# A change to a kernel

A Trainium2 kernel in raw Bass. Each change is traced through the code before it is run; then its result is given, and at the end why.

## The inputs

The reference program's inputs, by name, type and shape:

~~~text
x: float32 [4, 48, 48, 128]
L0_conv_in_proj_w: float32 [512, 128]
L0_conv_conv_w: float32 [256, 1, 3, 3]
L0_conv_conv_b: float32 [256]
L0_conv_x_proj_w: float32 [4, 40, 256]
L0_conv_dt_proj_w: float32 [4, 256, 8]
L0_conv_dt_proj_b: float32 [4, 256]
L0_conv_A_logs: float32 [1024, 16]
L0_conv_Ds: float32 [1024]
L0_conv_norm_g: float32 [256]
L0_conv_norm_b: float32 [256]
L0_conv_out_proj_w: float32 [128, 256]
L0_ffn_sigma: float32 [16]
L0_ffn_phi: float32 [4096, 16]
L0_ffn_M_u: float32 [4, 3, 128, 128]
L0_ffn_M_phi_plus: float32 [4, 16, 128, 128]
L0_ffn_M_phi_minus: float32 [4, 16, 128, 128]
L0_ffn_log_weights: float32 [4]
L0_ffn_gumbel: float32 [4]
L1_conv_fw0: float32 [128, 128, 32, 2]
L1_conv_fw1: float32 [128, 128, 32, 2]
L1_conv_w1: float32 [128, 512]
L1_conv_b1: float32 [512]
L1_conv_w2: float32 [512, 128]
L1_conv_b2: float32 [128]
L1_ffn_gate_w: float32 [64, 128]
L1_ffn_gate_b: float32 [64]
L1_ffn_weight1: float32 [64, 129, 512]
L1_ffn_weight2: float32 [64, 513, 128]
L2_conv_w_qkv: float32 [128, 384]
L2_conv_w_out: float32 [128, 128]
L2_conv_b_out: float32 [128]
L2_ffn_gate_w: float32 [64, 128]
L2_ffn_gate_b: float32 [64]
L2_ffn_weight1: float32 [64, 129, 512]
L2_ffn_weight2: float32 [64, 513, 128]
L3_conv_alpha_in: float32 [1]
L3_conv_beta_in: float32 [1]
L3_conv_W_la: float32 [128, 128]
L3_conv_b_la: float32 [128]
L3_conv_W_ga: float32 [128, 128]
L3_conv_b_ga: float32 [128]
L3_conv_W_lb: float32 [128, 128]
L3_conv_b_lb: float32 [128]
L3_conv_W_gb: float32 [128, 128]
L3_conv_b_gb: float32 [128]
L3_conv_alpha_o: float32 [1]
L3_conv_beta_o: float32 [1]
L3_conv_W_go: float32 [128, 128]
L3_conv_b_go: float32 [128]
L3_conv_W_lo: float32 [128, 128]
L3_conv_b_lo: float32 [128]
L3_ffn_router_w: float32 [128, 8]
L3_ffn_router_b: float32 [8]
L3_ffn_expert_w: float32 [8, 128, 128]
L3_ffn_expert_b: float32 [8, 128]
~~~

## The kernel

This version passes the check below. Parts that the changes do not touch are left out, as marked.

~~~python
from contextlib import ExitStack
import numpy as np
import concourse.bass as bass
from concourse import mybir
P = 128
B, H, W, C = 4, 48, 48, 128
S = H * W
T = B * S
G = T // 256
GB = G // B
HALF = S // 2
F32 = mybir.dt.float32
# ... lines 13 to 25 left out
        self.start, self.per, self.outer = self.base + self.n, per, (self.base, self.n)
# ... lines 27 to 49 left out
def layer_norm(nc, name, X, XN, eps):
    NT = 2 * G
    BY_DVE, STEP = 36, 12
# ... lines 53 to 102 left out
def norm_and_turn(nc, name, X, XN, eps, ident=None, out_of=None, stores=()):
# ... lines 104 to 106 left out
    with ExitStack() as ctx:
        def sb(n, shape):
            return ctx.enter_context(nc.sbuf_tensor(f"{name}_{n}", shape, F32))
# ... lines 110 to 112 left out
        ps = ctx.enter_context(nc.psum_tensor(name + "_ps", [P, 8, 512], F32)) if out_of is not None else None
# ... lines 114 to 124 left out
        with nc.Block() as block:
# ... lines 126 to 136 left out
            def _(dve):
                ch = Chain(dve, s["own"])
                ch.link(dve.memset(epst[:, :], eps))
                def stats(part):
                    at = slice(part * TP, (part + 1) * TP)
# ... lines 142 to 152 left out
                def scale(part):
                    at = slice(part * TP, (part + 1) * TP)
# ... lines 155 to 171 left out
            def _(act):
# ... lines 173 to 176 left out
                def root(part):
                    at = slice(part * TP, (part + 1) * TP)
# ... lines 179 to 208 left out
        ps = ctx.enter_context(nc.psum_tensor(name + "_ps", [P, 2, 512], F32))
# ... lines 210 to 252 left out
    rows = ctx.enter_context(nc.sbuf_tensor(name + "_bias", [P, total], F32R))
    ones = ctx.enter_context(nc.sbuf_tensor(name + "_ones", [P, P], F32R))
    with nc.sbuf_tensor(name + "_raw", [33, 2, total], F32) as raw, nc.sbuf_tensor(name + "_plain", [P, total], F32) as plain:
        at = [sum(widths[:i]) for i in range(len(widths))]
# ... lines 257 to 281 left out
WIN = 768
# ... lines 283 to 287 left out
def window(ap, section):
# ... lines 289 to 291 left out
    return ap.rearrange("p (h w) -> p w h", w=W)[:, n * 16:(n + 1) * 16, :]
# ... lines 293 to 298 left out
        def sb(name, shape, dt=F32):
            return ctx.enter_context(nc.sbuf_tensor("ss_" + name, shape, dt))
# ... lines 301 to 329 left out
        ps = ctx.enter_context(nc.psum_tensor("ss_ps", [P, 8, 512], F32))
# ... lines 331 to 383 left out
def project_and_convolve(nc, s, scan, b, v):
    ps, xc, y, win, wtap, XT, XTpad, xpad, rowsb, convw, convb, xpw, dsum, dtr, sz = (v[n] for n in "ps xc y win wtap XT XTpad xpad rowsb convw convb xpw dsum dtr sz".split())
    dtw, dt, dtu, ringb, ringc, rows = (v[n] for n in "dtw dt dtu ringb ringc rows".split())
# ... lines 387 to 391 left out
    def at(c):
        return slice(c * R, (c + 1) * R)
    def inside(bank):
        return ps[:, bank, 0:R].rearrange("p (h w) -> p h w", w=W)
    with nc.Block() as block:
# ... lines 397 to 409 left out
        def _(pool):
# ... lines 411 to 415 left out
            pool.tensor_copy(XTpad[:, 1:49, 1:49], XT[:, :].rearrange("p (h w) -> p h w", w=W)).then_inc(s["framed"], 1)
        @block.tensor
        def _(pe):
# ... lines 419 to 435 left out
            for c in range(ON_PE):
                if c >= 2:
                    pe.wait_ge(s["gated"], c - 1)
                for t in range(9):
                    i, j = t // 3, t % 3
                    ins = pe.matmul(ps[:, 6 + c % 2, 0:R], wtap[:, t, :], XTpad[:, 8 * c + i:8 * c + i + 8, j:j + W], start=t == 0, stop=t == 8)
# ... lines 442 to 512 left out
        def _(dve):
            ch = Chain(dve, s["conv_own"])
            for d, first in ((0, 0), (1, 8 * ON_PE)):
                dve.wait_ge(s["padded"], NCH if d == 0 else NCH + len(LATE))
                out = y[:, d, :].rearrange("p (h w) -> p h w", w=W)[:, first:H, :]
                for t in range(9):
                    i, j = t // 3, t % 3
                    tap = xpad[:, d, first + i:H + i, j:j + W]
# ... lines 521 to 530 left out
            across = rowsb[64:128, :].rearrange("p (w h) -> p h w", h=H)
            ranks = dtr[64:96, :].rearrange("p (w h) -> p h w", h=H)
            for c in range(NCH):
                dve.wait_ge(s["made"], c + 1)
                dve.tensor_copy(across[:, 8 * c:8 * c + 8, :], ps[64:128, 2 * (c % 3), 0:R].rearrange("p (h w) -> p h w", w=W)).then_inc(s["odd_kept"], 1)
                dve.wait_ge(s["even_kept"], c + 1)
                dve.tensor_copy(ranks[:, 8 * c:8 * c + 8, :], dtr[0:32, at(c)].rearrange("p (h w) -> p h w", w=W))
# ... lines 538 to 543 left out
def scan_windows(nc, s, pre, b, v):
    ps, xc, y, dtw, a_neg, zero, ident = (v[n] for n in "ps xc y dtw a_neg zero ident".split())
    drive, hid, weighed, ringb, ringc, dt, dtu, dtr, last, rows = (v[n] for n in "drive hid weighed ringb ringc dt dtu dtr last rows".split())
# ... lines 547 to 554 left out
    SIDE = 256
    side = flat[:, 1536 + WIN:1536 + WIN + SIDE]
# ... lines 557 to 580 left out
    with nc.Block() as block:
        @block.sync
        def _(sp):
            def load(ring, t, half, sem):
                k, n = SECTIONS[t // NST]
                row = 64 * (k % 2) + 32 * half + NST * (k // 2) + t % NST
# ... lines 587 to 613 left out
        def _(pe):
            def step_input(i, d, at):
                k, n = SECTIONS[i]
                weights = dtw[:, k, d * P:(d + 1) * P]
                return pe.matmul(side, weights, dtr[:, n * WIN + at:n * WIN + at + SIDE], start=True, stop=True)
            def step_sum(i, d, at):
                pe.wait_ge(s["soft"], D2 * i + d + 1)
                pe.matmul(side, ident[:, :], dt[:, i % 2, d, at:at + SIDE], start=True, stop=False, skip_group_check=True)
                return pe.matmul(side, ident[:, :], dtu[:, i % 2, d, at:at + SIDE], start=False, stop=True, skip_group_check=True)
# ... lines 623 to 627 left out
            def add_weighed(t, d, a, e):
                n = t % NST
                return pe.matmul(acc[:, d * WIN + a:d * WIN + e], ident[:, :], weighed[:, t % DEEP, d, a:e], start=n == 0 and e - a == 512, stop=n == NST - 1, skip_group_check=True)
            for t in range(STATES):
                i, n = t // NST, t % NST
                beside(t + 2)
                if 0 <= n - FIRST_Y < 3 * D2:
                    d, part = (n - FIRST_Y) // 3, (slice(0, 1), slice(1, 3), slice(3, 4))[(n - FIRST_Y) % 3]
                    for a, e, rhs in list(pieces(y[:, d, :], SECTIONS[i], d))[part]:
                        pe.matmul(acc[:, a:e], ident[:, :], rhs, start=False, stop=False, skip_group_check=True)
                pe.wait_ge(s["weighted"], t + 1)
                pe.wait_ge(s["pool_weighted"], t + 1)
                if n == 0:
# ... lines 641 to 645 left out
                    pe.matmul(ps[:, 1, :], zero[:, :], bc(zero[:, None, :], [P, 4, P]), start=True, stop=False, skip_group_check=True)
# ... lines 647 to 652 left out
        def _(act):
            def keep_step(t):
                i, stage, d, at, count = job(t)
                act.wait_ge(s["z_full"], count)
                if stage:
                    act.activation(dt[:, i % 2, d, at:at + SIDE], side, ACT.Copy).then_inc(s["z_kept"], 1)
                else:
                    act.activation(dt[:, i % 2, d, at:at + SIDE], side, ACT.Relu)
                    act.activation(dtu[:, i % 2, d, at:at + SIDE], side, ACT.Abs).then_inc(s["z_kept"], 1)
# ... lines 662 to 784 left out
def norm_gate_project(nc, s, b, v):
    ps, y, xb, over, eps, ng, nb, wout, x_out = (v[n] for n in "ps y xb over eps ng nb wout x_out".split())
# ... lines 787 to 789 left out
    def at(c):
        return slice(c * R, (c + 1) * R)
# ... lines 792 to 877 left out
ROWS_T = S // RES
# ... lines 879 to 886 left out
PART_SLOTS = tuple(TRIO * n for n in PART_TRIOS)
# ... lines 888 to 895 left out
HALF_E = C // 2
# ... lines 897 to 902 left out
        def part(name, shape, dt=F32):
# ... lines 904 to 910 left out
        ps = held.enter_context(nc.psum_tensor("fq_ps", [P, 8, 512], F32))
# ... lines 912 to 920 left out
def taps_to_bins(nc, w, x_dram, ps, U, turned, fe, fa, sign, far, far_r, mats, lags, wgt, root, taps_dram):
# ... lines 922 to 926 left out
    at = SLOTS_F * STACK + RES * NK
# ... lines 928 to 930 left out
    with ExitStack() as ctx:
        def sb(name, shape):
            return ctx.enter_context(nc.sbuf_tensor("bw_" + name, shape, F32))
# ... lines 934 to 940 left out
        with nc.Block() as block:
# ... lines 942 to 967 left out
            def _(pe):
                pe.wait_ge(s["blank"], 2)
                pe.wait_ge(s["phi_loaded"], 32)
                for kg in range(GROUPS_K):
                    for k in range(4):
                        for q in range(2):
                            ins = pe.matmul(bank(kg)[AT_IM * q:AT_IM * q + RES, k * SLOTS_F:(k + 1) * SLOTS_F], by_lag[:, :, 4 * kg + k], fa[0:ROWS_T, q, :],
                                            start=True, stop=True, skip_group_check=True)
# ... lines 976 to 978 left out
                for n in range(TRIOS):
                    if n >= 8:
                        pe.wait_ge(s["lowered"], n - 7)
                    for j in range(TRIO):
                        slot = TRIO * n + j
                        ins = pe.matmul(bank(GROUPS_K + n)[0:STACK, j * 2 * RES:(j + 1) * 2 * RES], taps[:, slot, :], fe[:, slot, :],
                                        start=True, stop=True, skip_group_check=True)
# ... lines 986 to 1013 left out
            def _(dve):
                ch = Chain(dve, s["own"])
                for rows in (slice(32, 64), slice(96, 128)):
# ... lines 1017 to 1049 left out
def to_bins(nc, w, ps, U, turned, fe, fa, mats, lags, wgt, bins_dram, mats_dram):
# ... lines 1051 to 1071 left out
    with ExitStack() as ctx:
# ... lines 1073 to 1089 left out
        with nc.Block() as block:
            @block.tensor
            def _(pe):
# ... lines 1093 to 1096 left out
                def turn(ph, cg):
                    pair, first, slots = ph // 2, PART_SLOTS[0] * (ph % 2), PART_SLOTS[ph % 2]
                    for r in range(2):
                        bank_free(turned_at(ph, cg, r))
                    for c in range(8):
                        for r in range(2):
                            rows = slice(ROWS_T * r, ROWS_T * (r + 1))
                            for q in range(2):
                                ins = pe.matmul(bank(turned_at(ph, cg, r))[AT_IM * q:AT_IM * q + RES, c * slots:(c + 1) * slots],
                                                flat[rows, RES * pair:RES * (pair + 1), 8 * cg + c], fa[rows, q, first:first + slots],
                                                start=True, stop=True, skip_group_check=True)
                            if c == 7:
                                ins.then_inc(s["made"], 1)
                def bin_slots(ph, i):
                    n = binned_at(ph, i)
                    bank_free(n)
                    for j in range(TRIO):
                        for r in range(2):
                            at = (2 * j + r) * 2 * RES
                            ins = pe.matmul(bank(n)[:, at:at + 2 * RES], ax[:, TRIO * i + j, r, :], fe[:, PART_SLOTS[0] * (ph % 2) + TRIO * i + j, :],
                                            start=True, stop=True, skip_group_check=True)
# ... lines 1118 to 1173 left out
            def _(sp):
                def store_mats(n):
                    if n:
                        sp.wait_ge(s["cut_low"], PIECES * n)
                    for i, (wide, thin) in enumerate(((mats[2], lags[2]), (mats[2], lags[2]), (mats[3], lags[3]))):
                        rows, few = slice(TAPS * i, TAPS * (i + 1)), slice(STACK + LAGS * i, STACK + LAGS * (i + 1))
# ... lines 1180 to 1203 left out
STRETCH = (4, 3, 3, 4, 3, 3, 4, 3)
PARTS_Y = tuple(a + b for a, b in zip(STRETCH[0::2], STRETCH[1::2]))
def mix_bins(nc, w, bins_dram, taps_dram, mats_dram, prod_dram, back_dram):
# ... lines 1207 to 1212 left out
    def quads_of(stretch):
        first = sum(STRETCH[:stretch])
        return range(first, first + STRETCH[stretch])
# ... lines 1216 to 1219 left out
    with ExitStack() as ctx:
        def sb(name, shape, dt=F32):
            return ctx.enter_context(nc.sbuf_tensor("mb_" + name, shape, dt))
# ... lines 1223 to 1227 left out
        ps = ctx.enter_context(nc.psum_tensor("mb_ps", [P, 8, 512], F32))
        s = Signals(nc, "mb", "blank taps_loaded bins_loaded arranged " + " ".join(f"chunk{n}" for n in range(2 * CHUNKS_H)) + " made by_act by_dve multiplied prod_act prod_dve stored0 stored1 stored2 stored3 turned_loaded inverted back_act back_dve back_stored")
        stored = [s[f"stored{y}"] for y in range(4)]
        chunk_loaded = [s[f"chunk{n}"] for n in range(2 * CHUNKS_H)]
        def load_mats(eng, n, chunk):
            part = slice(chunk * PIECE, (chunk + 1) * PIECE)
# ... lines 1234 to 1243 left out
        def keep_fills(eng, copy, sem, c, h, stretch, odd):
            for n in (4 * stretch + odd, 4 * stretch + 2 + odd):
                eng.wait_ge(s["made"], filled(c, h, n) + 1)
                if n == odd and c:
                    eng.wait_ge(s["multiplied"], 4 * (2 * c + h - 1))
                copy(*fill_part(h, n)).then_inc(sem, 1)
        def keep_products(eng, copy, sem, block_, y):
            eng.wait_ge(s["multiplied"], 4 * block_ + y + 1)
# ... lines 1252 to 1259 left out
        with nc.Block() as block:
            @block.tensor
            def _(pe):
                def fill(c, h, n):
# ... lines 1264 to 1266 left out
                    for e in range(2):
                        first = (h * HALF_E + 2 * n + e) * P
                        ins = pe.matmul(ps[:, n % 4, e * COLS:(e + 1) * COLS], mats[:, first:first + P], taps[:, c % 2, :], start=True, stop=True, skip_group_check=True)
                    ins.then_inc(s["made"], 1)
                def multiply(c, h, stretch):
# ... lines 1272 to 1279 left out
                    for q in quads_of(stretch):
                        at = (q - part_of(y)[0]) * HALF_E
                        for m in range(2):
                            for g in range(4):
                                n = 4 * q + g
                                ins = pe.matmul(ps[32 * g:32 * g + 8, 4 + y % 2, at:at + HALF_E], bins[:, c % 2, n, 1 - m:3 - m, :].rearrange("p m b -> p (m b)"),
                                                mix[:, h, 2 * n + m, :], start=m == 0, stop=m == 1, skip_group_check=True)
                    if stretch % 2:
                        ins.then_inc(s["multiplied"], 1)
                def invert(c, j):
# ... lines 1290 to 1293 left out
                    pe.matmul(ps[0:TALL, 6 + j % 2, :], fi[:, j, :], prod_t[:, j, :], start=True, stop=True, skip_group_check=True).then_inc(s["inverted"], 1)
# ... lines 1295 to 1315 left out
            def _(pool):
                for c in range(TRIOS):
                    pool.wait_ge(s["bins_loaded"], 16 * (c + 1))
                    if c >= 2:
                        pool.wait_ge(s["multiplied"], 4 * (2 * c - 2))
                    def into(m):
# ... lines 1322 to 1324 left out
                    pool.tensor_copy(into(1), source(0))
                    pool.tensor_copy(into(2), source(1))
                    pool.tensor_scalar(into(0), source(1), -1.0, None, ALU.mult).then_inc(s["arranged"], 1)
# ... lines 1328 to 1423 left out
def from_bins(nc, w, back_dram, x_dram, out_dram):
    HALF_R = RES // 2
    STEP, RING_Z = 3, 3
    STEPS = HALF_R // STEP
    with ExitStack() as ctx:
        def sb(name, shape):
            return ctx.enter_context(nc.sbuf_tensor("fb_" + name, shape, F32))
        ff, X = sb("ff", [PART_ROWS[0], 2, 32]), sb("x", [P, HALF_R, B, C])
        Z = sb("z", [PART_ROWS[0], RING_Z, 2, 2, STEP, B * C])
        ps = ctx.enter_context(nc.psum_tensor("fb_ps", [P, 8, 512], F32))
# ... lines 1434 to 1438 left out
        with nc.Block() as block:
            @block.sync
            def _(sp):
                def load(n):
                    if n >= RING_Z:
                        sp.wait_ge(s["made"], STEP * (n - RING_Z + 1))
                    for half in range(2):
                        for u in range(2):
                            first = HALF_R * u + STEP * n
                            rows = back_dram[first:first + STEP, PART_ROWS[0] * half:PART_ROWS[0] * half + PART_ROWS[half], :].rearrange("i p x -> p i x")
                            sp.dma_start(Z[0:PART_ROWS[half], n % RING_Z, half, u, :, :], rows).then_inc(s[loaded[n % RING_Z]], 16)
# ... lines 1450 to 1465 left out
            def _(pe):
                pe.wait_ge(s["fetched"], 16 * (1 + 2 * B))
                for i in range(HALF_R):
# ... lines 1469 to 1473 left out
                    for u in range(2):
                        for half in range(2):
                            first = ROWS_T * u + 32 * (1 - half)
                            ins = pe.matmul(ps[first:first + 32, i % 8, :], ff[0:PART_ROWS[half], half, :], Z[0:PART_ROWS[half], n % RING_Z, half, u, i % STEP, :], start=True, stop=True, skip_group_check=True)
# ... lines 1478 to 1485 left out
NF = H // 2 + 1
NR = B * H
PAIRS = H // 2
NW = 5
def fourier_mixer(nc, X, xn_dram, w):
    with ExitStack() as ctx:
        def sb(name, shape, dt=F32):
            return ctx.enter_context(nc.sbuf_tensor("ff_" + name, shape, dt))
# ... lines 1494 to 1498 left out
        with ExitStack() as inner:
            def part(name, shape):
                return inner.enter_context(nc.sbuf_tensor("ff_" + name, shape, F32))
            ident, dft, idft = part("ident", [P, P]), part("dft", [2 * W, 6 * NF]), part("idft", [4 * NF, 2 * W])
            weights = part("weights", [P, NF, 2, C])
            early, late = part("early", [P, 3 * NF * NR]), part("late", [P, 2 * PAIRS * 2 * C])
            spectrum = early[:, :].rearrange("c (m f r) -> c m f r", m=3, f=NF)
            modes = early[0:4 * NF, 0:6 * 4 * C].rearrange("m (u r c) -> m u r c", u=6, r=4)
            rows = late[0:2 * W, 0:2 * PAIRS * C].rearrange("w (u q c) -> w u q c", u=2, q=PAIRS)
# ... lines 1508 to 1516 left out
def transform_rows(nc, name, axis, xn_dram, dft, rows, spectrum, fw, weights, fetched):
    with ExitStack() as ctx:
        ps = ctx.enter_context(nc.psum_tensor(name + "_ps", [P, 8, 512], F32))
# ... lines 1520 to 1523 left out
        with nc.Block() as block:
            @block.sync
            def _(sp):
                def fetch(b):
                    img = xn_dram[b * S:(b + 1) * S, :]
                    for half in range(2):
                        if b >= 2:
                            sp.wait_ge(s["made"], 8 * (b - 2) + 4 + 4 * half)
                        part = slice(half * PAIRS // 2, (half + 1) * PAIRS // 2)
                        if axis == 0:
                            src = img.rearrange("(q p) c -> p q c", q=PAIRS)
                            sp.dma_start(rows[:, b % 2, part, :], src[:, part, :]).then_inc(loaded[2 * (b % 2) + half], 16)
                        else:
                            src = img.rearrange("(h u q) c -> u h q c", h=H, u=2)
                            for u in range(2):
                                sp.dma_start(rows[u * H:(u + 1) * H, b % 2, part, :], src[u, :, part, :]).then_inc(loaded[2 * (b % 2) + half], 16)
# ... lines 1540 to 1558 left out
            def _(act):
                for b in range(B):
                    for n in range(8):
                        act.wait_ge(s["made"], b * 8 + n + 1)
                        at = b * H + 6 * n
# ... lines 1564 to 1567 left out
        ps = ctx.enter_context(nc.psum_tensor(name + "_ps", [P, 8, 512], F32))
# ... lines 1569 to 1588 left out
def inverse_rows(nc, name, axis, idft, ident, mixed, modes, HT):
    GROUPS = B * PAIRS // 4
    with ExitStack() as ctx:
        ps = ctx.enter_context(nc.psum_tensor(name + "_ps", [P, 8, 512], F32))
        s = Signals(nc, name, "turned kept made added")
        with nc.Block() as block:
            @block.tensor
            def _(pe):
# ... lines 1597 to 1603 left out
                def back(g):
# ... lines 1605 to 1607 left out
                    for r in range(4):
                        ins = pe.matmul(ps[:, 4 + g % 4, r * 2 * W:(r + 1) * 2 * W], modes[:, g % 6, r, :], idft[:, :], start=True, stop=True)
# ... lines 1610 to 1624 left out
            def _(dve):
                for g in range(GROUPS):
# ... lines 1627 to 1630 left out
                    else:
                        out = HT[:, b * S:(b + 1) * S].rearrange("c (h u q) -> c q u h", h=H, u=2)[:, 4 * n:4 * n + 4, :, :]
# ... lines 1633 to 1636 left out
        def sb(name, shape):
            return ctx.enter_context(nc.sbuf_tensor("mlp_" + name, shape, F32))
# ... lines 1639 to 1641 left out
        ps = ctx.enter_context(nc.psum_tensor("mlp_ps", [P, 8, 512], F32))
# ... lines 1643 to 1682 left out
NE = 64
# ... lines 1684 to 1693 left out
        def sb(n, shape, dt=F32):
            return ctx.enter_context(nc.sbuf_tensor(f"{name}_{n}", shape, dt))
# ... lines 1696 to 1708 left out
def expert_weights(nc, name, w, X, XN, weights, ident, pooled, slots, loaded):
# ... lines 1710 to 1712 left out
    per = len(chunks) // B
    with ExitStack() as ctx:
        def sb(n, shape):
            return ctx.enter_context(nc.sbuf_tensor(f"{name}_{n}", shape, F32))
# ... lines 1717 to 1723 left out
        ps = ctx.enter_context(nc.psum_tensor(name + "_ps", [P, 8, 512], F32))
# ... lines 1725 to 1731 left out
        with nc.Block() as block:
# ... lines 1733 to 1739 left out
            def _(dve):
                ch = Chain(dve, s["own"])
                ch.link(dve.memset(eps[:, :], 1e-5))
                def stats(part):
                    at = slice(part * TP, (part + 1) * TP)
# ... lines 1745 to 1755 left out
                def scale(part):
                    at = slice(part * TP, (part + 1) * TP)
# ... lines 1758 to 1789 left out
            def _(act):
                def scale(part):
                    at = slice(part * TP, (part + 1) * TP)
# ... lines 1793 to 1795 left out
                def root(part):
                    at = slice(part * TP, (part + 1) * TP)
# ... lines 1798 to 1806 left out
                def store(i):
                    b, g, ng = chunks[i]
                    half = slice(b % 2 * NE, b % 2 * NE + NE)
                    act.wait_ge(s["made"], i + 1)
                    act.activation(weights[half, b // 2, (g - b * GB) * 256:(g - b * GB + ng) * 256], ps[half, 3 + i % 3, 0:ng * 256], ACT.Identity, bias=gate_b[half, :]).then_inc(s["stored"], 1)
# ... lines 1812 to 1830 left out
            def _(pe):
# ... lines 1832 to 1841 left out
                def gates(i):
# ... lines 1843 to 1848 left out
                for i in range(len(chunks)):
                    turn(i)
                    if i:
                        gates(i - 1)
                gates(len(chunks) - 1)
# ... lines 1854 to 1859 left out
        ps = ctx.enter_context(nc.psum_tensor(name + "_ps", [P, 8, 512], F32))
# ... lines 1861 to 1898 left out
def expert_layers(nc, name, w, pooled, outs, slots, loaded):
    NG = NE // GE
    SLOTS = len(loaded)
    with ExitStack() as ctx:
        def sb(n, shape):
            return ctx.enter_context(nc.sbuf_tensor(f"{name}_{n}", shape, F32))
        b1, flat = sb("b1", [P, NE, 4]), sb("flat", [P, 2, 512])
        pre, hid, ident = sb("pre", [P, 2, 4, GE, ROWS_E]), sb("hid", [P, 2, 4, GE, ROWS_E]), sb("ident", [P, P])
        ps = ctx.enter_context(nc.psum_tensor(name + "_ps", [P, 6, 512], F32))
        s = Signals(nc, name, "start made flat_ready turned biased hid_ready done stored")
        with nc.Block() as block:
# ... lines 1910 to 1917 left out
            def _(pe):
                def first(g):
# ... lines 1920 to 1940 left out
                first(0)
                pe.wait_ge(s["start"], 32)
                for g in range(NG + 1):
# ... lines 1944 to 1947 left out
                    if g + 1 < NG:
                        first(g + 1)
# ... lines 1950 to 1988 left out
def scatter_tokens(nc, name, w, weights, outs, X):
    with ExitStack() as ctx:
        def sb(n, shape):
            return ctx.enter_context(nc.sbuf_tensor(f"{name}_{n}", shape, F32))
        rows, b2 = sb("rows", [P, NPAIR, C]), sb("b2", [P, C])
        ps = ctx.enter_context(nc.psum_tensor(name + "_ps", [P, 8, 512], F32))
        s = Signals(nc, name, "loaded moved0 moved1 rows_ready made added")
        with nc.Block() as block:
            @block.sync
            def _(sp):
                for half in range(2):
                    sp.dma_start(b2[half * NE:half * NE + NE, :], w["b2"]).then_inc(s["loaded"], 16)
# ... lines 2001 to 2005 left out
            def _(pe):
                for i in range(NPAIR * 5):
# ... lines 2008 to 2012 left out
                    for m in range(4 if n < 4 else 2):
                        for h in range(2):
                            half = slice(h * NE, h * NE + NE)
                            ins = pe.matmul(ps[:, (2 * i + h) % 8, m * C:(m + 1) * C], tile_of(weights[half, pair, :], 4 * n + m), rows[half, pair, :], start=True, stop=True)
# ... lines 2017 to 2037 left out
        def sb(n, shape, dt=F32):
            return ctx.enter_context(nc.sbuf_tensor("at_" + n, shape, dt))
# ... lines 2040 to 2062 left out
        ps = ctx.enter_context(nc.psum_tensor("at_ps", [P, 8, 512], F32))
# ... lines 2064 to 2138 left out
def project_heads(nc, s, vv, fetched):
    ps, high, xb, qk, vn, ssq, scale, wqkv, squares = (vv[n] for n in "ps high xb qk vn ssq scale wqkv squares".split())
    R = R_ORDER
    HALF_S = S // 2
    with nc.Block() as block:
# ... lines 2144 to 2172 left out
        def _(dve):
# ... lines 2174 to 2189 left out
            lower(QUERIES, slice(0, S))
            invert(KEYS)
            ch.link(dve.tensor_scalar(high[:, KEYS, 0:HALF_S], qk[:, KEYS, 0:HALF_S], scale[:, 1:2], None, ALU.mult))
            lower(KEYS, slice(0, HALF_S))
            dve.wait_ge(s["rounded"], 1)
            lower(KEYS, slice(HALF_S, S))
def maxima_groups():
    return [(t, h, u) for t in range(NT_) for h in range(2) for u in range(NCH)]
def maxima_due(p):
    pairs = NCH * NT_ // 2
    first, last = 5, pairs - 3
    total = 2 * NT_ * NCH
    return 0 if p < first else min(total, (p - first + 1) * total // (last - first))
def pair_of_heads(nc, s, pair, build, vv, following, fetched):
    ps, packs, high, qk, top, neg, topT, ident, max_dram = (vv[n] for n in "ps packs high qk top neg topT ident max_dram".split())
    v, OT, kept, inv, probs, xb, xt_dram, added, ones_v = (vv[n] for n in "v OT kept inv probs xb xt_dram added ones_v".split())
    R = R_ORDER
    HALF_R = R // 2
# ... lines 2208 to 2216 left out
        at = (2 * build + h) * DH
        for kind, rows in ROWS.items():
# ... lines 2219 to 2221 left out
    def tiles():
        return [(2 * h + a, h, slice(HALF_R * a, HALF_R * (a + 1))) for h in range(2) for a in range(2)]
    def divide(eng, c):
        for n, h, part in tiles():
            at, rows = (2 * pair + h) * DH, slice(DH * n, DH * (n + 1))
            ins = eng.tensor_tensor(OT[at:at + DH, c * R + part.start:c * R + part.stop], kept[rows, 0, :], inv[rows, :], ALU.mult)
        ins.then_inc(s["divided"], 1)
    def divide_in_turn(pool, c):
        for n, h, part in tiles():
            at, rows = (2 * pair + h) * DH, slice(DH * n, DH * (n + 1))
# ... lines 2232 to 2237 left out
    with nc.Block() as block:
        @block.tensor
        def _(pe):
# ... lines 2241 to 2264 left out
            def apply(n):
# ... lines 2266 to 2269 left out
                for tile, h, part in tiles():
                    ins = pe.matmul(acc[DH * tile:DH * (tile + 1), 0, :], v[:, j, 2 * pair + h, :], probs[:, n % 4, h, part],
                                    start=j == 0, stop=j == NT_ - 1, skip_group_check=True)
                ins.then_inc(s["used"], 1)
            def sum_up(p):
                j = p % PAIRS_J
                pe.wait_ge(s["added"], p + 1)
                for tile, h, part in tiles():
                    ins = pe.matmul(acc[DH * tile:DH * (tile + 1), 1, :], ones_v[:, :], added[:, p % 2, h, part],
                                    start=False, stop=j == PAIRS_J - 1, skip_group_check=True)
# ... lines 2280 to 2382 left out
                sp.dma_start(max_dram, topT[0:2 * NT_, :]).then_inc(s["stored"], 16)
                sp.wait_ge(s["stored"], 16)
                sp.dma_start(packs[96:97, build, QUERIES, :, :].rearrange("a h s -> a (h s)").bitcast(F32), max_dram.rearrange("(a m) p -> a (m p)", a=1)).then_inc(s["placed"], 16)
                sp.wait_ge(s["placed"], 16)
def global_norm(nc, name, V, alpha, beta, scale, shift):
    with ExitStack() as ctx:
        def sb(n, shape):
            return ctx.enter_context(nc.sbuf_tensor(f"{name}_{n}", shape, F32))
        a, bt, sums, sq, total = sb("a", [P, 1]), sb("bt", [P, 1]), sb("sums", [P, 1]), sb("sq", [P, 4]), sb("total", [P, 1])
        mean, var, over, junk, eps = sb("mean", [P, 1]), sb("var", [P, 1]), sb("over", [P, P]), sb("junk", [P, T // 4]), sb("eps", [P, 1])
        neg = sb("neg", [P, 1])
        ps = ctx.enter_context(nc.psum_tensor(name + "_ps", [P, 2, 512], F32))
        load_all(nc, name + "_load", [(a[:, :], spread(alpha, 1)), (bt[:, :], spread(beta, 1))])
        s = Signals(nc, name, "own summed mean_ready squared total_ready var_ready rooted")
        flat = V[:, :, :, :].rearrange("p g t c -> p (g t c)")
        with nc.Block() as block:
            @block.vector
            def _(dve):
                ch = Chain(dve, s["own"])
                dve.memset(over[:, :], 1.0 / (T * C))
                dve.memset(eps[:, :], 1e-5)
                ch.link(dve.tensor_reduce(sums[:, :], flat, AX.X, ALU.add))
                dve.sem_inc(s["summed"], 1)
                dve.wait_ge(s["mean_ready"], 1)
                ch.link(dve.tensor_copy(mean[:, :], ps[:, 0, 0:1]))
                dve.tensor_scalar(neg[:, :], mean[:, :], -1.0, None, ALU.mult).then_inc(s["summed"], 1)
                dve.wait_ge(s["squared"], 4)
                dve.tensor_reduce(total[:, :], sq[:, :], AX.X, ALU.add).then_inc(s["total_ready"], 1)
                dve.wait_ge(s["var_ready"], 1)
                ch.link(dve.tensor_copy(var[:, :], ps[:, 1, 0:1]))
                dve.sem_inc(s["total_ready"], 1)
                dve.wait_ge(s["rooted"], 1)
                ch.link(dve.reciprocal(var[:, :], var[:, :]))
                ch.link(dve.tensor_tensor(scale[:, :], var[:, :], a[:, :], ALU.mult))
                ch.link(dve.scalar_tensor_tensor(shift[:, :], neg[:, :], scale[:, :], bt[:, :], ALU.mult, ALU.add))
            @block.tensor
            def _(pe):
                pe.wait_ge(s["summed"], 1)
                pe.matmul(ps[:, 0, 0:1], over[:, :], sums[:, :], start=True, stop=True).then_inc(s["mean_ready"], 1)
                pe.wait_ge(s["total_ready"], 1)
                pe.matmul(ps[:, 1, 0:1], over[:, :], total[:, :], start=True, stop=True).then_inc(s["var_ready"], 1)
            @block.scalar
            def _(act):
                act.wait_ge(s["summed"], 2)
                for n in range(4):
                    act.activation(junk[:, :], flat[:, n * (T // 4):(n + 1) * (T // 4)], ACT.Square, bias=neg[:, :], accum_out=sq[:, n:n + 1]).then_inc(s["squared"], 1)
                    act.wait_ge(s["squared"], n + 1)
                act.wait_ge(s["total_ready"], 2)
                act.activation(var[:, :], var[:, :], ACT.Sqrt, bias=eps[:, :]).then_inc(s["rooted"], 1)
        s.end()
def triangle(nc, X, k_dram, w):
    with ExitStack() as ctx:
        def sb(n, shape):
            return ctx.enter_context(nc.sbuf_tensor("tr_" + n, shape, F32))
        ident = sb("ident", [P, P])
        wab, wo = sb("wab", [P, 512]), sb("wo", [P, 2, C])
        zs, zb, ks, kb = sb("zs", [P, 1]), sb("zb", [P, 1]), sb("ks", [P, 1]), sb("kb", [P, 1])
        load_all(nc, "tr_load", [(ident[:, :], w["ident"]), (wab[:, :], w["wab"]), (wo[:, :, :], w["wo"])])
        ones, (bab, bo) = bias_rows(nc, ctx, "tr_b", [w["bab"], w["bo"]])
        ZT = sb("zt", [P, T])
        with nc.sbuf_tensor("tr_z", [P, G, 2, C], F32) as Z:
            layer_norm(nc, "tr_ln", X, Z, 1e-6)
            global_norm(nc, "tr_gz", Z, w["alpha_in"], w["beta_in"], zs, zb)
            with nc.Block() as block:
                @block.vector
                def _(dve):
                    zf = Z[:, :, :, :].rearrange("p g t c -> p (g t c)")
                    dve.tensor_scalar(zf, zf, zs[:, :], zb[:, :], ALU.mult, ALU.add)
            transpose_tokens(nc, "tr_tr", Z, lambda g: ZT[:, bass.ds(g * 256, 256)].rearrange("c (p t) -> c t p", t=2), ident)
        K = sb("k", [P, G, 2, C])
        triangle_products(nc, ZT, wab, bab, ones, k_dram, K)
        global_norm(nc, "tr_gk", K, w["alpha_o"], w["beta_o"], ks, kb)
        triangle_output(nc, ZT, K, ks, kb, wo, bo, ones, ident, X)
PAIRS = H // 2
GAP = 64
def triangle_products(nc, ZT, wab, bab, ones, k_dram, K):
    CHANNELS = C // 2
    GROUPS_C = CHANNELS // 8
    BUSY = GAP + W
    with ExitStack() as ctx:
# ... lines 2463 to 2469 stand in the diff
        def halves(bank):
# ... lines 2471 to 2476 stand in the diff
                pool.memset(zimg[:, :, W:GAP], 0.0).then_inc(s["cleared"], 1)
            @block.scalar
            def _(act):
                def stage(b):
                    if b:
                        act.wait_ge(s["projected"], b * PAIRS)
                    act.activation(zimg[:, :, 0:W], ZT[:, b * S:(b + 1) * S].rearrange("c (h w) -> c h w", h=H), ACT.Copy).then_inc(s["staged"], 1)
# ... lines 2484 to 2496 stand in the diff
                        gate(b * PAIRS + p)
                    if b + 1 < B:
                        stage(b + 1)
                    for n in range(0, GROUPS_C, 2):
                        keep(b, n)
            @block.vector
            def _(dve):
                def multiply(b, p):
                    m = b * PAIRS + p
                    dve.wait_ge(s["gated"], m + 1)
                    if b and p == 0:
# ... lines 2508 to 2519 stand in the diff
                        multiply(b, p)
                    for n in range(1, GROUPS_C, 2):
                        keep(b, n)
            @block.tensor
            def _(pe):
# ... lines 2525 to 2551 stand in the diff
                for b in range(B):
                    sp.wait_ge(s["kept_act"], (b + 1) * GROUPS_C // 2)
                    sp.wait_ge(s["kept_dve"], (b + 1) * GROUPS_C // 2)
                    for half in range(2):
                        sp.dma_start(k_dram[b * S:(b + 1) * S, CHANNELS * half:CHANNELS * (half + 1)].rearrange("(i j) c -> i j c", i=H), kimg[GAP * half:GAP * half + H, :, :]).then_inc(s[f"stored{b}"], 16)
                    sp.wait_ge(s[f"stored{b}"], 32)
                    sp.dma_start(K[:, b * GB:(b + 1) * GB, :, :], k_dram[b * S:(b + 1) * S, :].rearrange("(g p t) c -> p g t c", p=P, t=2)).then_inc(s["loaded"], 16)
                sp.wait_ge(s["loaded"], 16 * B)
        s.end()
def triangle_output(nc, ZT, K, ks, kb, wo, bo, ones, ident, X):
    with ExitStack() as ctx:
        def sb(n, shape):
            return ctx.enter_context(nc.sbuf_tensor("to_" + n, shape, F32))
        U = 4
        stage, turned, gate, prod = sb("stage", [P, U, 2, C]), sb("turned", [P, U, 2, P]), sb("gate", [P, U, 256]), sb("prod", [P, U, 256])
        ps = ctx.enter_context(nc.psum_tensor("to_ps", [P, 2 * U, 512], F32))
        s = Signals(nc, "to", "staged turned kept made gated own added")
        with nc.Block() as block:
            @block.vector
            def _(dve):
                ch = Chain(dve, s["own"])
                def scale(g):
                    if g >= U:
                        dve.wait_ge(s["turned"], g - U + 1)
                    dve.tensor_scalar(stage[:, g % U, :, :], K[:, g, :, :], ks[:, :], kb[:, :], ALU.mult, ALU.add).then_inc(s["staged"], 1)
                def add(g):
                    u = g % U
                    dve.wait_ge(s["gated"], g + 1)
                    ch.link(dve.tensor_tensor(prod[:, u, :], gate[:, u, :], ps[:, U + u, 256:512], ALU.mult))
                    out = X[:, g, :, :].rearrange("p t c -> p (t c)")
                    dve.tensor_tensor(out, out, prod[:, u, :], ALU.add).then_inc(s["added"], 1)
                for g in range(2):
                    scale(g)
                for g in range(G):
                    if g + 2 < G:
                        scale(g + 2)
                    add(g)
            @block.tensor
            def _(pe):
                def turn(g):
                    pe.wait_ge(s["staged"], g + 1)
                    if g >= U:
                        pe.wait_ge(s["kept"], g - U + 1)
                    for t in range(2):
                        ins = pe.transpose(ps[:, g % U, t * P:(t + 1) * P], stage[:, g % U, t, :], ident[:, :])
                    ins.then_inc(s["turned"], 1)
                def project(g):
                    u = g % U
                    if g >= U:
                        pe.wait_ge(s["added"], g - U + 1)
                    pe.matmul(ps[:, U + u, :], ones[:, :], bo, start=True, stop=False, skip_group_check=True)
                    for t in range(2):
                        pe.matmul(ps[:, U + u, t * C:(t + 1) * C], ZT[:, g * 256 + t:(g + 1) * 256:2], wo[:, 0, :], start=False, stop=True, skip_group_check=True)
                    pe.wait_ge(s["kept"], g + 1)
                    for t in range(2):
                        ins = pe.matmul(ps[:, U + u, (2 + t) * C:(3 + t) * C], turned[:, u, t, :], wo[:, 1, :], start=False, stop=True, skip_group_check=True)
                    ins.then_inc(s["made"], 1)
                turn(0)
                for g in range(G):
                    if g + 1 < G:
                        turn(g + 1)
                    project(g)
            @block.scalar
            def _(act):
                def keep(g):
                    act.wait_ge(s["turned"], g + 1)
                    if g >= U:
                        act.wait_ge(s["made"], g - U + 1)
                    act.activation(turned[:, g % U, :, :].rearrange("c t p -> c (t p)"), ps[:, g % U, 0:256], ACT.Copy).then_inc(s["kept"], 1)
                def gates(g):
                    act.wait_ge(s["made"], g + 1)
                    if g >= U:
                        act.wait_ge(s["added"], g - U + 1)
                    act.activation(gate[:, g % U, :], ps[:, U + g % U, 0:256], ACT.Sigmoid).then_inc(s["gated"], 1)
                keep(0)
                for g in range(G):
                    if g + 1 < G:
                        keep(g + 1)
                    gates(g)
        s.end()
NX = 8
# ... lines 2633 to 2637 left out
def top2_experts(nc, X, w):
    with ExitStack() as ctx:
        def sb(n, shape):
            return ctx.enter_context(nc.sbuf_tensor("moe_" + n, shape, F32))
# ... lines 2642 to 2644 left out
        gates = sb("gates", [P, 2 * G, NX])
# ... lines 2646 to 2650 left out
        ps = ctx.enter_context(nc.psum_tensor("moe_ps", [P, 8, 512], F32))
        logits_of_tokens(nc, ps, XT, router, router_b, ident, gates, blocks, w["eb"])
        route(nc, gates)
        mix_experts(nc, ctx, ps, X, XT, ident, gates, blocks, ew, ew_high, ew_low)
def logits_of_tokens(nc, ps, XT, router, router_b, ident, gates, blocks, eb):
    def chunks_in(n):
        return range(GROUP * n, min(GROUP * (n + 1), CHUNKS_T))
    with nc.sbuf_tensor("lg_kept", [P, GROUPS_T, CHUNK], F32) as kept:
        s = Signals(nc, "lg", "blank made kept turned gated diagonal")
        with nc.Block() as block:
            @block.tensor
            def _(pe):
                pe.wait_ge(s["blank"], 2)
                for n in range(GROUPS_T):
                    for c in chunks_in(n):
                        at = 32 * (c % GROUP)
                        ins = pe.matmul(ps[at:at + NX, n, :], router[:, :], XT[:, CHUNK * c:CHUNK * (c + 1)], start=True, stop=True, skip_group_check=True)
# ... lines 2668 to 2681 left out
            def _(dve):
                dve.memset(ps[:, 0:GROUPS_T, :], 0.0).then_inc(s["blank"], 1)
                dve.memset(blocks[:, :, :], 0.0).then_inc(s["blank"], 1)
                for n in range(GROUPS_T):
                    g = len(chunks_in(n))
                    dve.wait_ge(s["turned"], n + 1)
                    out = gates[:, 16 * n:16 * n + GROUP * g, :].rearrange("p (g t) e -> p t g e", t=GROUP)
# ... lines 2689 to 2697 left out
def mix_experts(nc, ctx, ps, X, XT, ident, gates, blocks, ew, ew_high, ew_low):
    PAIRS_T, QUADS_T = G, G // 2
    tiles = X.rearrange("p g t c -> p (g t) c")
# ... lines 2701 to 2703 left out
    sums = ctx.enter_context(nc.sbuf_tensor("moe_sums", [P, 2, 2, C], F32))
# ... lines 2705 to 2714 left out
    with nc.Block() as block:
        @block.tensor
        def _(pe):
            for n in range(GROUPS_T):
                rows = rows_in(n)
                ins = pe.transpose(ps[0:rows, n, 0:P], gates[:, 16 * n:16 * n + rows // NX, :].rearrange("p t e -> p (t e)"), ident[:, :])
                ins.then_inc(s["turned"], 1)
            pe.wait_ge(s["kept_t"], GROUPS_T)
            for i in range(QUADS_T):
# ... lines 2724 to 2726 left out
                pe.matmul(quad_bank(i), gates_t[0:rows, n, :], blocks[0:rows, 4 * (i % 4):4 * (i % 4) + 4, :].rearrange("p t c -> p (t c)"),
                          start=True, stop=True, skip_group_check=True).then_inc(s["bias_made"], 1)
# ... lines 2729 to 2742 left out
        def _(act):
# ... lines 2744 to 2746 left out
            def scale(v, t):
                act.wait_ge(s["made"], 4 * v + 2 * t + 2)
                at_least(act, s["halved"], 2 * (v - 2) + t + 1)
                for e in range(SHARE):
                    gate = gates[:, 2 * v + t, SHARE + e:SHARE + e + 1]
# ... lines 2752 to 2787 left out
        def _(dve):
            def weigh(v):
                for e in range(SHARE):
                    for t in range(2):
# ... lines 2792 to 2796 left out
                        ins = dve.scalar_tensor_tensor(out, expert_bank(v, t, 0)[:, e * C:(e + 1) * C], gates[:, 2 * v + t, e:e + 1], out, ALU.mult, ALU.add)
# ... lines 2798 to 2816 left out
def route(nc, gates):
    n = 2 * G
    with ExitStack() as ctx:
        def sb(name, shape):
            return ctx.enter_context(nc.sbuf_tensor("rt_" + name, shape, F32))
# ... lines 2822 to 2825 left out
        with nc.Block() as block:
            @block.vector
            def _(dve):
# ... lines 2829 to 2836 left out
                ch.link(dve.tensor_reduce(top[:, :], gates[:, :, :], AX.X, ALU.max))
                first_of(gates[:, :, :], top)
                ch.link(dve.tensor_copy(mask[:, :, :], equal[:, :, :]))
                ch.link(dve.scalar_tensor_tensor(rest[:, :, :], mask[:, :, :], LOWEST, gates[:, :, :], ALU.mult, ALU.add))
# ... lines 2841 to 2843 left out
                dve.tensor_tensor(gates[:, :, :], gates[:, :, :], wide(top), ALU.subtract).then_inc(s["centred"], 1)
                dve.wait_ge(s["exp_ready"], 1)
                ch.link(dve.tensor_tensor(gates[:, :, :], gates[:, :, :], mask[:, :, :], ALU.mult))
                ch.link(dve.tensor_reduce(top[:, :], gates[:, :, :], AX.X, ALU.add))
                ch.link(dve.reciprocal(top[:, :], top[:, :]))
                ch.link(dve.tensor_tensor(gates[:, :, :], gates[:, :, :], wide(top), ALU.mult))
            @block.scalar
            def _(act):
                act.wait_ge(s["centred"], 1)
                act.activation(gates[:, :, :], gates[:, :, :], ACT.Exp).then_inc(s["exp_ready"], 1)
# ... lines 2854 to 2859 left out
    x1, x2, rows, channels, maxima = scratch("x1", [T, C]), scratch("x2", [T, C]), scratch("rows", [T, C]), scratch("channels", [P, T + S]), scratch("maxima", [2 * NT_, P])
# ... lines 2861 to 2884 left out
        length, rows = around * RES, np.arange(ROWS_T >> n)
# ... lines 2886 to 2914 left out
def layout(inputs):
# ... lines 2916 to 2924 left out
    rows = [xp[(e, e + 2), DTR + NST * t:DTR + NST * (t + 1)].reshape(2 * NST, 256) for e in range(2) for t in range(2)]
# ... lines 2926 to 2952 left out
    turn = 2 * np.pi * (np.outer(np.arange(W), np.arange(NF)) % W) / W
    cos, sin = np.cos(turn), np.sin(turn)
    sin[:, [0, NF - 1]] = 0
    both = np.full(NF, 2.0)
    both[[0, NF - 1]] = 1
    stage["l1_conv"] = {
        "fw0": turned(f("fw0")[:, :, :NF], (2, 0, 3, 1), NF * P, 2 * C),
        "fw1": turned(f("fw1")[:, :, :NF], (2, 0, 3, 1), NF * P, 2 * C),
        "dft": np.kron(np.eye(2), np.concatenate([sin, cos, -sin], 1) / np.sqrt(W)).astype(np.float32),
        "idft": np.kron(np.eye(2), np.concatenate([cos * both, -sin * both], 1).T / np.sqrt(W)).astype(np.float32),
# ... lines 2963 to 2992 left out
def kernel(**inputs):
# ... lines 2994 to 3013 left out
    return result.results[0]["out"].reshape(B, H, W, C)
~~~

## The check

Each version is built for the chip and then run in the instruction-level simulator with its race detector on. The run must end, and the outputs must be finite and agree with the reference within bounds. A version can fail by a data race, a semaphore race, a deadlock, NaN or inf, wrong values, a read of memory that it has not written, or a refusal by the build. The simulator fills memory that was never written with NaN and refuses most reads of bytes that still belong to an earlier tile.

## Change 1, to the kernel above

~~~diff
--- before.py
+++ after.py
@@ -2463,7 +2463,7 @@
         def sb(name, shape):
             return ctx.enter_context(nc.sbuf_tensor("tp_" + name, shape, F32))
         zimg, gates = sb("zimg", [P, H, GAP]), sb("gates", [P, 4, 2, C])
-        ab, kimg = sb("ab", [W, 2, H, C]), sb("kimg", [BUSY, H, CHANNELS])
+        ab, kimg = sb("ab", [BUSY, 2, H, CHANNELS]), sb("kimg", [BUSY, H, CHANNELS])
         ps = ctx.enter_context(nc.psum_tensor("tp_ps", [P, 8, 512], F32))
         s = Signals(nc, "tp", "cleared blank staged projected gated multiplied made kept_act kept_dve stored0 stored1 stored2 stored3 loaded")
         flat = zimg[:, :, :].rearrange("p h w -> p (h w)")
@@ -2471,6 +2471,11 @@
             return ps[:, bank, :].rearrange("w (n m c) -> w n m c", n=2, m=2)
         def made_of(n):
             return ps[0:BUSY, 4 + n % 4, 0:8 * H].rearrange("i (c j) -> i j c", c=8)
+        def kept_at(n):
+            first = CHANNELS // 2 * (n % 2) + 8 * (n // 2)
+            return kimg[:, :, first:first + 8]
+        def of_part(ap, part):
+            return ap.rearrange("w n (s p k) -> w n s p k", s=2, p=2)[:, :, :, part, :]
         with nc.Block() as block:
             @block.gpsimd
             def _(pool):
@@ -2484,13 +2489,13 @@
                 def gate(m):
                     act.wait_ge(s["projected"], m + 1)
                     if m >= 4:
-                        act.wait_ge(s["multiplied"], 2 * (m - 3))
+                        act.wait_ge(s["multiplied"], 4 * (m - 3))
                     act.activation(gates[0:BUSY, m % 4, :, :], halves(m % 4)[0:BUSY, :, 0, :], ACT.Sigmoid).then_inc(s["gated"], 1)
                 def keep(b, n):
                     act.wait_ge(s["made"], b * GROUPS_C + n + 1)
                     if b and n == 0:
                         act.wait_ge(s[f"stored{b - 1}"], 32)
-                    act.activation(kimg[:, :, 8 * n:8 * n + 8], made_of(n), ACT.Copy).then_inc(s["kept_act"], 1)
+                    act.activation(kept_at(n), made_of(n), ACT.Copy).then_inc(s["kept_act"], 1)
                 stage(0)
                 for b in range(B):
                     for p in range(PAIRS):
@@ -2508,12 +2513,14 @@
                         dve.wait_ge(s["made"], b * GROUPS_C)
                     for half in range(2):
                         at = slice(GAP * half, GAP * half + W)
-                        dve.tensor_tensor(ab[0:W, :, 2 * p + half, :], gates[at, m % 4, :, :], halves(m % 4)[at, :, 1, :], ALU.mult).then_inc(s["multiplied"], 1)
+                        for part in range(2):
+                            into = ab[GAP * part:GAP * part + W, :, 2 * p + half, :].rearrange("w n (s k) -> w n s k", s=2)
+                            dve.tensor_tensor(into, of_part(gates[at, m % 4, :, :], part), of_part(halves(m % 4)[at, :, 1, :], part), ALU.mult).then_inc(s["multiplied"], 1)
                 def keep(b, n):
                     dve.wait_ge(s["made"], b * GROUPS_C + n + 1)
                     if b and n == 1:
                         dve.wait_ge(s[f"stored{b - 1}"], 32)
-                    dve.tensor_copy(kimg[:, :, 8 * n:8 * n + 8], made_of(n)).then_inc(s["kept_dve"], 1)
+                    dve.tensor_copy(kept_at(n), made_of(n)).then_inc(s["kept_dve"], 1)
                 dve.memset(ps[32:GAP, 4:8, :], 0.0).then_inc(s["blank"], 1)
                 for b in range(B):
                     for p in range(PAIRS):
@@ -2525,27 +2532,31 @@
                 def project(b, p):
                     m = b * PAIRS + p
                     if m >= 4:
-                        pe.wait_ge(s["multiplied"], 2 * (m - 3))
+                        pe.wait_ge(s["multiplied"], 4 * (m - 3))
                     out = ps[0:BUSY, m % 4, :]
                     pe.matmul(out, flat[:, 2 * GAP * p:2 * GAP * p + BUSY], wab[:, :], start=True, stop=False)
                     pe.matmul(out, ones[:, 0:BUSY], bab, start=False, stop=True).then_inc(s["projected"], 1)
                 def products(b, n):
                     m = b * GROUPS_C + n
                     if m >= 4:
-                        pe.wait_ge(s["kept_act"] if m % 2 == 0 else s["kept_dve"], m // 2 - 1)
+                        pe.wait_ge(s["kept_act"], m // 2 - 1)
+                        pe.wait_ge(s["kept_dve"], m // 2 - 1)
                     for c in range(8):
-                        for half in range(2):
-                            channel, at = CHANNELS * half + 8 * n + c, GAP * half
-                            ins = pe.matmul(ps[at:at + H, 4 + n % 4, c * H:(c + 1) * H], ab[0:W, 0, :, channel], ab[0:W, 1, :, channel], start=True, stop=True, skip_group_check=True)
-                    ins.then_inc(s["made"], 1)
+                        for part in range(2):
+                            rows = slice(GAP * part, GAP * part + W)
+                            for half in range(2):
+                                channel, at = CHANNELS // 2 * half + 4 * n + c, GAP * half
+                                ins = pe.matmul(ps[at:at + H, 4 + (n + part) % 4, c * H:(c + 1) * H], ab[rows, 0, :, channel], ab[rows, 1, :, channel], start=True, stop=True, skip_group_check=True)
+                            if c == 7:
+                                ins.then_inc(s["made"], 1)
                 pe.wait_ge(s["cleared"], 1)
                 pe.wait_ge(s["blank"], 1)
                 for b in range(B):
                     pe.wait_ge(s["staged"], b + 1)
                     for p in range(PAIRS):
                         project(b, p)
-                    pe.wait_ge(s["multiplied"], 2 * PAIRS * (b + 1))
-                    for n in range(GROUPS_C):
+                    pe.wait_ge(s["multiplied"], 4 * PAIRS * (b + 1))
+                    for n in range(0, GROUPS_C, 2):
                         products(b, n)
             @block.sync
             def _(sp):
~~~

### Trace

1. Hunks in order:
- `ab` goes from `[W, 2, H, C]` to `[BUSY, 2, H, CHANNELS]`, that is [48,2,48,128] to [112,2,48,64]. `kimg` [112,48,64] is unchanged.
- New helpers: `kept_at(n)` picks a slice of `kimg`, and `of_part` picks 2x32 of 128 channels.
- ACT `gate` waits on `multiplied` at `4 * (m - 3)`. ACT `keep` writes `kept_at(n)`.
- DVE `multiply` issues four ops instead of two, into partitions 0:48 and 64:112 of `ab`. DVE `keep` writes `kept_at(n)`.
- PE `project` waits at 4(m-3). `products` handles two groups per call, waits on both kept semaphores, writes banks 4+(n+part)%4 and increments `made` twice. The block wait becomes 4*PAIRS*(b+1), and the loop steps by 2.

2. Space. Old `ab` takes 2*48*128*4 = 49152 B per partition and the new one 2*48*64*4 = 24576 B. The footprint falls, so no space question arises.

3. Channel map on the write side. `of_part` splits c = 64s + 32p + k, with k in 0..31, and keeps p = part. `into` splits the 64 columns as 32s + k. Channel 64s+32*part+k therefore lies in partitions 64*part.. at column 32s+k. The shapes are [48,2,2,32] on all three operands.

4. Channel map on the read side. PE reads column `CHANNELS // 2 * half + 4 * n + c` = 32*half+4n+c, with n in 0,2,4,6 and c in 0..7. At n=0 that is k 0..7; at n=4, 16..23; at n=6, 24..31. The largest column is 32+24+7 = 63, in bounds. The true channel is 64*half + 32*part + 4n + c.

5. Channel map into `kimg`. Part 0 is group n: `first` = 8*(n//2) = 4n. Part 1 is group n+1, which is odd: `first` = 32+8*(n//2) = 32+4n. Group 1 goes to 32..39, group 6 to 24..31, group 7 to 56..63. The eight slices cover 0..63 once. Output row 64*half selects the channel half, and SP stores `kimg[GAP * half:...]` to columns 64*half onward. Column 32*part+4n+c is the true channel within its half, so the map closes.

6. Are the DVE operands legal? `gates` is the only SBUF tensor input; the other is in PSUM, so neither the two-PSUM-input rule nor the different-quadrant hang with two SBUF inputs applies. Starts are 0 or 64 with 48 partitions. Free dims are n, s, k: the PSUM operand has steps 256, 64, 1, which do not merge. The Trainium skill's page on DVE scalar operands gives the tensor_tensor layout as three 3-D patterns, and its SBUF page carries partitions in a separate channel count, so three free dims fit. No step crosses partitions. Output start differs from input start for half != part; the old line also did that for half 1, moving 64 to 0, and the present lanes merely add 0 to 64. This is the same start-partition shift in the other direction, with 0 and 64 both quadrant starts; the skill lists only a hold, not a fault, when starts change.

7. PE operands. `ab[rows, 0, :, channel]` has 48 partitions from 0 or 64 and 48 elements at step 64. Output is 48 partitions from 0 or 64, 48 columns, at most 8*48 = 384 fp32, inside one bank. Row starts 0 and 64 with K=48 fit a 64-row tile, and the output start chooses column tile 0 or 64.

8. Can two row tiles write one PSUM bank at once? Part 0 (rows 0..47) and part 1 (rows 64..111) alternate and may overlap in the array. The Trainium skill's PSUM page reports that writes from different row tiles of one tiling mode into one bank x quadrant collide. Part 0 goes to bank 4+n%4 with n even: banks 4, 6, 4, 6. Part 1 goes to 5, 7, 5, 7. A bank in 4..7 only ever sees one row tile. The projections use full rows but banks 0..3. The choice of `(n + part) % 4` closes this one.

9. Accumulation flags. Every product matmul is start and stop in one, on its own columns. Clearing the bank's bits leaves data, so columns written for earlier c survive. No group is open across them.

10. `made`. For c=7, part 0's half-1 matmul increments, then part 1's. At b=0, n=0 the values are 1 and 2; at b=1, n=4 they are 13 and 14; at the end 31 and 32. ACT keep(b, n even) waits for 8b+n+1: group 4 of b=1 needs 13, met by part 0's increment. DVE keep(1,5) needs 14, met by part 1's. Are earlier matmuls of that bank finished? The tensor-engine page says matmuls complete in program order, so the last one covers the rest. When ACT reads bank 4 the PE may still be in bank 5, a different bank.

11. Reuse of banks 4..7. m=4: bank 4 held group 0 (ACT's first keep) and bank 5 group 1 (DVE's first); both waits ask 4//2-1 = 1. m=6 asks 2, for groups 2 and 3. m=8 (b=1, n=0) asks 3, for groups 4 and 5. Last m=30 asks 14, for groups 26 and 27, the 14th of each engine. Calls m=0 and 2 are covered by `blank`. Exact on both sides.

12. `multiplied`. Each m adds 4. Gate and project at m=4 wait for 4, all four reads of slot and bank 0; m=50 waits for 188 = 4*47, covering m=46; m=95 waits for 368 = 4*92. Before the products of b the wait is 96(b+1), 384 at the end, which is all 96*4. The only increments are on DVE, in order, and no unscaled wait remains in the printed lines.

13. Overwriting `ab`. `if b and p == 0` waits for made >= 8b, reached by part 1 of n=6 of the previous image. All PE reads of both partition halves precede it in completion.

14. Unwritten bytes. `ab` rows 48..63 are never written; PE reads only 0:48 and 64:112. In these, n, all 48 rows and all 64 columns are filled by 24 p, 2 halves and 2 parts. `made_of` reads PSUM 0:112; rows 48..63 come from `dve.memset(ps[32:GAP, 4:8, :], 0.0)` and the products write 0..47 and 64..111. No NaN enters.

15. Cycle check. PE at m=4 waits for keeps of groups 0 and 1, which need made 1 and 2, already issued. At m=8, the needed keeps 4 and 5 of b=0 do not depend on stores. ACT keep(1,0) waits for stored0, whose DMAs need kept counts of 4 each, both from b=0. DVE multiply(1,0) comes after its b=0 keeps and needs gated 25, which needs project(1,0) after products(0,6); m=6 needs only kept 2. No cycle.

16. `kimg` reuse: ACT's first keep of b and DVE's first odd keep both wait for `stored{b-1}` at 32, and later keeps follow on their queues. The two engines write disjoint columns.

17. Weighing. No fault was found. The riskiest new access is the pair of different-row-tile matmuls in flight together, and the bank index `4 + (n + part) % 4` with even n keeps them in separate banks. Next is the 0-to-64 output shift of the DVE multiply, legal by start and dims. The forecast is that the check passes.

Verdict before the run: it passes the check (chance of passing: 90 in 100).

### Result

The version passed the check.

## Why change 1 passed

A near version failed with a data race:

~~~text
PsumBankConflict: PSUM bank conflict (core 0): PE WRITE(tp_ps) and the earlier PE WRITE(tp_ps) both use PSUM bank 4, partitions 0-31, and nothing orders them: the earlier instruction is PE instruction #36497 and engine PE is only synchronized with PE instructions through #36496. PSUM collision: two Tensor Engine matmuls from different row tiles (stationary operands at SBUF partitions 0 and 64, tiling mode 64x64) write the same PSUM bank quadrant (partitions 0-47 and 0-47) without ordering. The PE array runs different row tiles of one tiling mode concurrently; on trn2 this is NRT error 1004 (PSUM_COLLISION) at 4 or more fp32 columns per matmul and silently wrong sums at 1-2 columns.
[cut]
~~~

From that version to this one:

~~~diff
--- before.py
+++ after.py
@@ -2471,7 +2471,8 @@
             return ps[:, bank, :].rearrange("w (n m c) -> w n m c", n=2, m=2)
         def made_of(n):
-            return ps[0:BUSY, 4 + n % 4, 0:8 * H].rearrange("i (p c j) -> i j p c", p=2, c=4)
+            return ps[0:BUSY, 4 + n % 4, 0:8 * H].rearrange("i (c j) -> i j c", c=8)
         def kept_at(n):
-            return kimg[:, :, :].rearrange("i j (p k) -> i j p k", p=2)[:, :, :, 4 * n:4 * n + 4]
+            first = CHANNELS // 2 * (n % 2) + 8 * (n // 2)
+            return kimg[:, :, first:first + 8]
         def of_part(ap, part):
             return ap.rearrange("w n (s p k) -> w n s p k", s=2, p=2)[:, :, :, part, :]
@@ -2539,12 +2540,14 @@
                     m = b * GROUPS_C + n
                     if m >= 4:
-                        pe.wait_ge(s["kept_act"] if m % 2 == 0 else s["kept_dve"], m // 2 - 1)
-                    for c in range(4):
+                        pe.wait_ge(s["kept_act"], m // 2 - 1)
+                        pe.wait_ge(s["kept_dve"], m // 2 - 1)
+                    for c in range(8):
                         for part in range(2):
-                            for side in range(2):
-                                rows, at = slice(GAP * part, GAP * part + W), GAP * side
-                                channel, column = CHANNELS // 2 * side + 4 * n + c, 4 * part + c
-                                ins = pe.matmul(ps[at:at + H, 4 + n % 4, column * H:(column + 1) * H], ab[rows, 0, :, channel], ab[rows, 1, :, channel], start=True, stop=True, skip_group_check=True)
-                    ins.then_inc(s["made"], 1)
+                            rows = slice(GAP * part, GAP * part + W)
+                            for half in range(2):
+                                channel, at = CHANNELS // 2 * half + 4 * n + c, GAP * half
+                                ins = pe.matmul(ps[at:at + H, 4 + (n + part) % 4, c * H:(c + 1) * H], ab[rows, 0, :, channel], ab[rows, 1, :, channel], start=True, stop=True, skip_group_check=True)
+                            if c == 7:
+                                ins.then_inc(s["made"], 1)
                 pe.wait_ge(s["cleared"], 1)
                 pe.wait_ge(s["blank"], 1)
@@ -2554,5 +2557,5 @@
                         project(b, p)
                     pe.wait_ge(s["multiplied"], 4 * PAIRS * (b + 1))
-                    for n in range(GROUPS_C):
+                    for n in range(0, GROUPS_C, 2):
                         products(b, n)
             @block.sync
~~~

The change spreads the channels over two row tiles, and each channel's contraction stays whole in one of them: `ab[rows, ...]` starts at partition 0 for part 0 and at 64 for part 1, and the two alternate in one PE stream. The place where it could most easily break is the output bank.

The near version wrote both parts to `4 + n % 4`, separated only by `column = 4 * part + c`. Its message names bank 4 and stationary operands at partitions 0 and 64. Both 48-column outputs start at partition 0, and nothing orders them. Disjoint columns do not help. The rule stands in the message and on the Trainium skill's PSUM page: two unordered TensorE writes from different row tiles of one tiling mode into one bank and quadrant collide.

Here `4 + (n + part) % 4`, together with `range(0, GROUPS_C, 2)`, gives part 0 banks 4 and 6 and part 1 banks 5 and 7. Within 4 to 7, no bank is ever shared by the two row tiles.

Each call now fills two banks, one drained by ACT and one by DVE. So `products` waits for both `kept_act` and `kept_dve` at `m // 2 - 1`, and each part increments `made` at `c == 7`. `made_of` then reads, for each half of the channels, eight channels of one part, and `kept_at` places even groups in columns 0 to 31 and odd groups in 32 to 63. No chip run is shown.

The trace in hindsight. The forecast was right. Step 8 decided it: it asked whether two row tiles can meet in one bank and closed that with the bank index, the very point on which the near version failed. Steps 10 and 11 closed the new semaphore counts: `made` ends at 32, and m=30 waits for 14 keeps of each engine. Steps 3 to 5 closed the channel map. The pass settles, for the simulator and the build, step 6's reading of the DVE operands with three free dims and a start moved from 0 to 64. It says nothing about the chip. No step rested on left-out lines.

To carry over. When matmuls are spread over row tiles starting at partitions 0 and 64, check that the two tiles' outputs never share a PSUM bank and quadrant unordered. Disjoint columns are not enough, and where an extra bank filled is drained by another engine, refilling it must be ordered after that reader too.
